# A change to a kernel

A Trainium2 kernel in Tile for eight cores. Each change is traced through the code before it is run; then its result is given, and at the end why.

## The reference

~~~python
import numpy as np
import jax
import jax.numpy as jnp
def _softmax(x, axis=-1):
    return jax.nn.softmax(x, axis=axis)
def _gelu(x):
    return jax.nn.gelu(x, approximate=True)
def _silu(x):
    return jax.nn.silu(x)
def _sigmoid(x):
    return jax.nn.sigmoid(x)
def _layernorm(x, axis=-1, eps=1e-05):
    m = jnp.mean(x, axis=axis, keepdims=True)
    v = jnp.var(x, axis=axis, keepdims=True)
    return (x - m) / jnp.sqrt(v + eps)
def _scatter_add(tgt, idx, src, axis=0):
    return tgt.at[idx].add(src)
def _segment_sum(src, seg, n):
    return jax.ops.segment_sum(src, seg, n)
kernel_name = 'mk_seq_postln_d1_jaxref_r2_bc0283'
def setup_float32(seed: int=0):
    np.random.seed(seed)
    _w = jnp.asarray
    def _L0_attn_setup():
        import jax, jax.numpy as jnp
        import numpy as np
        import math
        HIDDEN = 512
        N_HEADS = 16
        HEAD = HIDDEN // N_HEADS
        key = jax.random.key(0)
        k1, k2, k3 = jax.random.split(key, 3)
        encodings = jax.random.normal(k1, (2, 1024, HIDDEN), dtype=jnp.float32)
        W_attn = jax.random.normal(k2, (HIDDEN, 3 * HIDDEN), dtype=jnp.float32) * 0.02
        b_attn = jnp.zeros((3 * HIDDEN,), dtype=jnp.float32)
        W_out = jax.random.normal(k3, (HIDDEN, HIDDEN), dtype=jnp.float32) * 0.02
        b_out = jnp.zeros((HIDDEN,), dtype=jnp.float32)
        return {'encodings': encodings, 'W_attn': W_attn, 'b_attn': b_attn, 'W_out': W_out, 'b_out': b_out}
    _L0_attn_in = _L0_attn_setup()
    def _L0_ffn_setup():
        import jax, jax.numpy as jnp
        import numpy as np
        CAPACITY_FACTOR = 0.5
        key = jax.random.key(0)
        ks = jax.random.split(key, 5)
        B, S, D, F = (4, 2048, 512, 2048)
        scale_in = 1.0 / np.sqrt(D)
        scale_ff = 1.0 / np.sqrt(F)
        return {'hidden_states': jax.random.normal(ks[0], (B, S, D), dtype=jnp.float32), 'w_router': jax.random.normal(ks[1], (D,), dtype=jnp.float32) * scale_in, 'W1': jax.random.normal(ks[2], (D, F), dtype=jnp.float32) * scale_in, 'b1': jnp.zeros((F,), dtype=jnp.float32), 'W2': jax.random.normal(ks[3], (F, D), dtype=jnp.float32) * scale_ff, 'b2': jnp.zeros((D,), dtype=jnp.float32)}
    _L0_ffn_in = _L0_ffn_setup()
    _d = {'L0_attn_encodings': _L0_attn_in['encodings'], 'L0_attn_W_attn': _L0_attn_in['W_attn'], 'L0_attn_b_attn': _L0_attn_in['b_attn'], 'L0_attn_W_out': _L0_attn_in['W_out'], 'L0_attn_b_out': _L0_attn_in['b_out'], 'L0_ffn_w_router': _L0_ffn_in['w_router'], 'L0_ffn_W1': _L0_ffn_in['W1'], 'L0_ffn_b1': _L0_ffn_in['b1'], 'L0_ffn_W2': _L0_ffn_in['W2'], 'L0_ffn_b2': _L0_ffn_in['b2']}
    _x0 = _d['L0_attn_encodings']
    _d['L0_attn_encodings'] = jax.random.normal(jax.random.fold_in(jax.random.key(0), 1), (8, 1024, 512), dtype=_x0.dtype)
    del _x0
    return _d
def reference_float32(L0_attn_encodings, L0_attn_W_attn, L0_attn_b_attn, L0_attn_W_out, L0_attn_b_out, L0_ffn_w_router, L0_ffn_W1, L0_ffn_b1, L0_ffn_W2, L0_ffn_b2):
    def _L0_attn_ref(encodings, W_attn, b_attn, W_out, b_out):
        import jax, jax.numpy as jnp
        import numpy as np
        import math
        HIDDEN = 512
        N_HEADS = 16
        HEAD = HIDDEN // N_HEADS
        b, n, _ = encodings.shape
        qkv = encodings @ W_attn + b_attn
        q, k, v = jnp.split(qkv, 3, axis=-1)
        def to_heads(t):
            return t.reshape(b, n, N_HEADS, HEAD).transpose(0, 2, 1, 3)
        q, k, v = (to_heads(q), to_heads(k), to_heads(v))
        scores = jnp.einsum('bhki,bhqi->bhkq', k, q) / math.sqrt(HEAD)
        mask = jnp.arange(n)[:, None] <= jnp.arange(n)[None, :]
        scores = jnp.where(mask, scores, jnp.float32(-10000.0))
        attn = jax.nn.softmax(scores, axis=2)
        combined = jnp.einsum('bhkq,bhkl->bhql', attn, v)
        out = combined.transpose(0, 2, 1, 3).reshape(b, n, HIDDEN)
        return out @ W_out + b_out
    def _L0_ffn_ref(hidden_states, w_router, W1, b1, W2, b2):
        import jax, jax.numpy as jnp
        import numpy as np
        CAPACITY_FACTOR = 0.5
        B, S, D = hidden_states.shape
        k = int(S * CAPACITY_FACTOR)
        scores = jnp.einsum('bsd,d->bs', hidden_states, w_router)
        top_scores, top_idx = jax.lax.top_k(scores, k)
        weights = jax.nn.sigmoid(top_scores)
        selected = jnp.take_along_axis(hidden_states, top_idx[:, :, None], axis=1)
        h = jax.nn.gelu(jnp.einsum('bkd,df->bkf', selected, W1) + b1)
        processed = jnp.einsum('bkf,fd->bkd', h, W2) + b2
        update = weights[:, :, None] * processed
        def scatter_one(xb, ib, ub):
            return xb.at[ib].add(ub)
        output = jax.vmap(scatter_one)(hidden_states, top_idx, update)
        return output
    x = L0_attn_encodings
    x = _layernorm(x + _L0_attn_ref(x, L0_attn_W_attn, L0_attn_b_attn, L0_attn_W_out, L0_attn_b_out), axis=-1)
    x = _layernorm(x + _L0_ffn_ref(x, L0_ffn_w_router, L0_ffn_W1, L0_ffn_b1, L0_ffn_W2, L0_ffn_b2), axis=-1)
    return x
_drawn_inputs = setup_float32
def setup_float32(seed=0):
    import zlib
    import numpy as np
    out = dict(_drawn_inputs(seed))
    spreads = {'L0_attn_b_attn': (0.0, 0.1),
     'L0_attn_b_out': (0.0, 0.1),
     'L0_ffn_b1': (0.0, 0.513),
     'L0_ffn_b2': (0.0, 0.358)}
    factors = {'L0_attn_W_attn': 2.955}
    for name, (base, spread) in spreads.items():
        noise = np.random.default_rng([zlib.crc32(name.encode()), seed]).standard_normal(out[name].shape)
        drawn = base * np.exp(spread * noise) if base else spread * noise
        out[name] = jnp.asarray(drawn.astype(out[name].dtype))
    for name, factor in factors.items():
        out[name] = (out[name] * factor).astype(out[name].dtype)
    return out
def setup_inputs():
    return {k: jnp.asarray(v).astype(jnp.bfloat16) for k, v in setup_float32(0).items()}
def reference(**inputs):
    out = reference_float32(**{k: v.astype(jnp.float32) for k, v in inputs.items()})
    return jax.tree.map(lambda v: v.astype(jnp.bfloat16), out)
~~~

## The kernel

This version passes the check below.

~~~python
import math
from collections import deque
from contextlib import ExitStack
from concourse import bass, mybir
from concourse.libnrt import CoreAddress, get_dma_mask_from_physical, logical_to_physical_core_id
BF = mybir.dt.bfloat16
F32 = mybir.dt.float32
F16 = mybir.dt.float16
I32 = mybir.dt.int32
U32 = mybir.dt.uint32
AF = mybir.ActivationFunctionType
ALU = mybir.AluOpType
AX = mybir.AxisListType
ENG = mybir.EngineType
P = 128
B, S, D, F = 8, 1024, 512, 2048
H, HD = 16, 32
KD = D // P
NT = S // P
CW = 256
NCH = S // CW
FT = F // P
KSEL = S // 2
NW = KSEL // P
EPS = 1e-5
WIN = [(0, 128), (128, 256), (256, 384), (384, 1024)]
def input_shard_spec():
    return {"L0_attn_encodings": (("core_a", "core_b", "hbm"), None, None)}
def route(arm):
    r = arm.logical % 8
    root = logical_to_physical_core_id(arm.logical - r, arm.node_id_4)
    to = CoreAddress.from_physical(root)
    return r, dict(pid=to.pnc, routing_id=to.rid,
                   dma_engine_mask=get_dma_mask_from_physical(arm.pa.phys, root))
def arrivals(arm):
    root = logical_to_physical_core_id(arm.logical, arm.node_id_4)
    return sum(get_dma_mask_from_physical(
        logical_to_physical_core_id(arm.logical + r, arm.node_id_4), root).bit_count() for r in range(1, 8))
def kernel(tc, ins, outs):
    nc = tc.nc
    x = ins["L0_attn_encodings"]
    wa, ba = ins["L0_attn_W_attn"], ins["L0_attn_b_attn"]
    wo, bo = ins["L0_attn_W_out"], ins["L0_attn_b_out"]
    wr = ins["L0_ffn_w_router"]
    w1, b1 = ins["L0_ffn_W1"], ins["L0_ffn_b1"]
    w2, b2 = ins["L0_ffn_W2"], ins["L0_ffn_b2"]
    out = outs[0]
    groups = [list(range(8))]
    fin = nc.dram_tensor("fin", [S, D], BF)
    x1d = nc.dram_tensor("x1d", [S, D], BF)
    land = nc.dram_tensor("land", [B, S, D], BF)
    es = ExitStack()
    cst = es.enter_context(tc.sbuf_pool(name="cst", bufs=1))
    wrk = es.enter_context(tc.sbuf_pool(name="wrk", bufs=2))
    psS = es.enter_context(tc.psum_pool(name="psS", bufs=3))
    psA = es.enter_context(tc.psum_pool(name="psA", bufs=1))
    psF = es.enter_context(tc.psum_pool(name="psF", bufs=1))
    es_att = ExitStack()
    att = es_att.enter_context(tc.sbuf_pool(name="att", bufs=1))
    ep = es_att.enter_context(tc.sbuf_pool(name="ep", bufs=10))
    def sc(name, shape, dt):
        return cst.tile(shape, dt, name=name)
    def sa(name, shape, dt):
        return att.tile(shape, dt, name=name)
    xn = sa("xn", [P, NT, D], BF)
    xT = sa("xT", [P, KD, S], BF)
    Wa = sa("Wa", [P, KD, 3 * D], BF)
    Wo = sc("Wo", [P, KD, D], BF)
    W1 = sc("W1", [P, KD, F], BF)
    W2 = sc("W2", [P, FT, D], BF)
    QK = sa("QK", [P, 2, KD, S], BF)
    V = sa("V", [P, NT, H, HD + 1], BF)
    x1b = sc("x1b", [P, NT, D], BF)
    xv = x[0].rearrange("(t p) d -> p t d", p=P)
    wav = wa[:, :].rearrange("(k p) n -> p k n", p=P)
    brow = sc("brow", [28, P], BF)
    nc.gpsimd.dma_start(out=brow[0:12, :], in_=ba[:].rearrange("(r c) -> r c", c=P))
    nc.gpsimd.dma_start(out=brow[12:28, :], in_=b1[:].rearrange("(r c) -> r c", c=P))
    nc.sync.dma_start(out=xn[:, 0:2, :], in_=xv[:, 0:2, :])
    for n0 in (0, D, 2 * D, CW, D + CW, 2 * D + CW):
        nc.sync.dma_start(out=Wa[:, :, n0:n0 + CW], in_=wav[:, :, n0:n0 + CW])
    nc.sync.dma_start(out=xn[:, 2:4, :], in_=xv[:, 2:4, :])
    nc.sync.dma_start(out=xn[:, 4:8, :], in_=xv[:, 4:8, :])
    nc.sync.dma_start(out=Wo[:], in_=wo[:, :].rearrange("(k p) n -> p k n", p=P))
    wrb = sc("wrb", [P, D], BF)
    nc.sync.dma_start(out=wrb[:], in_=wr[:].partition_broadcast(P))
    bob = sc("bob", [P, D], BF)
    nc.sync.dma_start(out=bob[:], in_=bo[:].partition_broadcast(P))
    b2b = sc("b2b", [P, D], BF)
    nc.sync.dma_start(out=b2b[:], in_=b2[:].partition_broadcast(P))
    nc.sync.dma_start(out=W1[:], in_=w1[:, :].rearrange("(k p) n -> p k n", p=P))
    nc.sync.dma_start(out=W2[:], in_=w2[:, :].rearrange("(k p) n -> p k n", p=P))
    idb = sc("idb", [P, P], BF)
    nc.vector.memset(idb[:], 1.0)
    nc.gpsimd.affine_select(out=idb[:], in_=idb[:], pattern=[[1, P]], compare_op=ALU.is_equal,
                            fill=0.0, base=0, channel_multiplier=-1)
    idf = sc("idf", [P, P], F32)
    nc.vector.tensor_copy(idf[:], idb[:])
    tri = sc("tri", [P, P], BF)
    nc.vector.memset(tri[:], 1.0)
    nc.gpsimd.affine_select(out=tri[:], in_=tri[:], pattern=[[1, P]], compare_op=ALU.is_gt,
                            fill=0.0, base=0, channel_multiplier=-1)
    ones = sc("ones", [P, P], BF)
    nc.vector.memset(ones[:], 1.0)
    nc.vector.memset(V[:, :, :, HD:HD + 1], 1.0)
    iof = sa("iof", [P, KSEL], F32)
    nc.gpsimd.iota(iof[:], pattern=[[1, KSEL]], base=0, channel_multiplier=0,
                   allow_small_or_imprecise_dtypes=True)
    ioh = sc("ioh", [P, KSEL], F16)
    nc.vector.tensor_copy(ioh[:], iof[:])
    mhalf = sc("mhalf", [P, 2], F32)
    nc.vector.memset(mhalf[:], -0.5)
    pay = sc("pay", [P, NT, 4], BF)
    pidx = sc("pidx", [P, NT, 2], F32)
    nc.gpsimd.iota(pidx[:, :, 0], pattern=[[1, NT]], base=0, channel_multiplier=0,
                   allow_small_or_imprecise_dtypes=True)
    nc.gpsimd.iota(pidx[:, :, 1], pattern=[[0, NT]], base=0, channel_multiplier=1,
                   allow_small_or_imprecise_dtypes=True)
    nc.vector.tensor_copy(pay[:, :, 0:2], pidx[:])
    wsum = sc("wsum", [P, 1], F32)
    nc.vector.reduce_sum(wsum[:], wrb[:], axis=AX.X)
    bias = sc("bias", [P, D], F32)
    bT = sc("bT", [P, 28], F32)
    bTb = sc("bTb", [P, 28], BF)
    R = sc("R", [P, NT, H], F32)
    s_col = sc("s_col", [P, NT], F32)
    s_row = sc("s_row", [P, S], F32)
    C = sc("C", [P, NT, S], BF)
    def load_xT(t, pool=None, tag="f"):
        pt = (pool or psF).tile([P, KD, P], BF, name="ptx", tag=tag)
        for d in range(KD):
            nc.tensor.transpose(pt[:, d, :], xn[:, t, d * P:(d + 1) * P], idb[:])
        nc.vector.tensor_copy(xT[:, :, t * P:(t + 1) * P], pt[:])
    def qk_mm(ps, g, c0):
        for which in range(2):
            for d in range(KD):
                nc.tensor.matmul(ps[:, which * CW:(which + 1) * CW],
                                 Wa[:, d, which * D + g * P: which * D + (g + 1) * P],
                                 xT[:, d, c0:c0 + CW], start=(d == 0), stop=(d == KD - 1))
    def qk_out(ps, g, c0):
        nc.vector.tensor_tensor(QK[:, :, g, c0:c0 + CW], ps.rearrange("p (w c) -> p w c", w=2),
                                bT[:, g:g + 5:4].unsqueeze(2).to_broadcast([P, 2, CW]), ALU.add)
    def qk(g, j):
        ps = psF.tile([P, 512], F32, name="psqm", tag="f")
        qk_mm(ps[:], g, j * CW)
        qk_out(ps[:], g, j * CW)
    def v_mm(ps, t):
        for d in range(KD):
            nc.tensor.matmul(ps, xT[:, d, t * P:(t + 1) * P], Wa[:, d, 2 * D:3 * D],
                             start=(d == 0), stop=(d == KD - 1))
    def vproj(t):
        ps = psF.tile([P, 512], F32, name="psv", tag="f")
        v_mm(ps[:], t)
        nc.vector.tensor_copy(V[:, t, :, 0:HD], ps[:].rearrange("p (h e) -> p h e", h=H))
    scale = 1.0 / math.sqrt(HD)
    E = {}
    def score_unit(j, g, u):
        c0 = j * CW
        diag = u == j
        st = [psS.tile([P, 2, 512], F32, name=f"ps{a}", tag="s") for a in range(2)]
        for kk in range(2):
            kt = 2 * u + kk
            q0 = P if (diag and kk) else 0
            w = CW - q0
            for h in range(4):
                hs = slice(HD * h, HD * (h + 1))
                nc.tensor.matmul(st[h // 2][:, h % 2, kk * CW: kk * CW + w],
                                 QK[hs, 1, g, kt * P:(kt + 1) * P], QK[hs, 0, g, c0 + q0:c0 + CW],
                                 start=True, stop=True)
        n = 384 if diag else 512
        for a in range(2):
            e = ep.tile([P, 2, 512], BF, name="e", tag="e")
            nc.scalar.activation(e[:, :, 0:n], st[a][:, :, 0:n], AF.Exp, scale=scale)
            if diag:
                m = e[:, :, :].rearrange("p h (b c) -> p h b c", c=CW)[:, :, :, 0:P]
                nc.gpsimd.affine_select(out=m, in_=m, pattern=[[0, 2], [0, 2], [1, P]],
                                        compare_op=ALU.is_ge, fill=0.0, base=0, channel_multiplier=-1)
            E[j, g, u, a] = e
    AV = {}
    def av_unit(j, g, u, first, last):
        if first:
            AV[j, g] = psA.tile([P, 2, 4, HD + 1], F32, name="av", tag="a")
        av = AV[j, g]
        todo = [(kk, qi, h) for kk in range(2) for h in range(4) for qi in range(2)
                if not (u == j and kk == 1 and qi == 0)]
        for i, (kk, qi, h) in enumerate(todo):
            off = CW if (u == j and kk == 1) else kk * CW + qi * P
            nc.tensor.matmul(av[:, qi, h, :], E[j, g, u, h // 2][:, h % 2, off:off + P],
                             V[:, 2 * u + kk, 4 * g + h, :], start=(first and i == 0),
                             stop=(last and i == len(todo) - 1), skip_group_check=True)
        if last:
            rl = R[:, 2 * j:2 * j + 2, 4 * g:4 * g + 4]
            nc.vector.reciprocal(rl, av[:, :, :, HD])
            nc.vector.tensor_tensor(
                on[j][:, :, g * P:(g + 1) * P].rearrange("p q (h e) -> p q h e", h=4), av[:, :, :, 0:HD],
                rl.unsqueeze(3).to_broadcast([P, 2, 4, HD]), ALU.mult)
    on, OT, rs, mv, sr = {}, {}, {}, {}, {}
    def o_transpose(j, g):
        pt = psF.tile([P, 2, P], BF, name="pto", tag="f")
        for qi in range(2):
            nc.tensor.transpose(pt[:, qi, :], on[j][:, qi, g * P:(g + 1) * P], idb[:])
        nc.vector.tensor_copy(OT[j][:, g, :], pt[:].rearrange("p q c -> p (q c)"))
    def out_proj(j, qi):
        if qi == 0:
            mv[j] = wrk.tile([P, 2, 2], F32, name="mv", tag="mv")
            sr[j] = wrk.tile([P, 2], F32, name="sr", tag="sr")
        t = 2 * j + qi
        xr = wrk.tile([P, D], F32, name="xr", tag="xr")
        nc.gpsimd.tensor_tensor(xr[:], xn[:, t, :], bias[:], ALU.add)
        ps = psF.tile([P, 512], F32, name="pso", tag="f")
        for g in range(KD):
            nc.tensor.matmul(ps[:], OT[j][:, g, qi * P:(qi + 1) * P], Wo[:, g, :],
                             start=(g == 0), stop=(g == KD - 1))
        r = wrk.tile([P, D], F32, name="r", tag="r", bufs=4)
        rs[j, qi] = r
        nc.vector.tensor_tensor(r[:], ps[:], xr[:], ALU.add)
        st = wrk.tile([P, 6], F32, name="st", tag="st")
        nc.vector.bn_stats(st[:], r[:])
        nc.vector.bn_aggr(mv[j][:, qi, :], st[:])
        junk = wrk.tile([P, D], F32, name="junk", tag="junk", bufs=1)
        nc.vector.scalar_tensor_tensor(junk[:], r[:], 1.0, wrb[:], ALU.mult, ALU.mult,
                                       accum_out=sr[j][:, qi:qi + 1])
        if qi == 1:
            norm(j)
    finr = fin[:, :].rearrange("(t p) d -> p t d", p=P)
    x1r = x1d[:, :].rearrange("(t p) d -> p t d", p=P)
    def norm(j):
        mean, var = mv[j][:, :, 0], mv[j][:, :, 1]
        t1 = wrk.tile([P, 2], F32, name="t1", tag="t1")
        rstd = wrk.tile([P, 2], F32, name="rstd", tag="rstd")
        nb = wrk.tile([P, 2], F32, name="nb", tag="nb")
        nc.vector.tensor_scalar(t1[:], var, EPS, None, ALU.add)
        nc.gpsimd.tensor_tensor(rstd[:], t1[:], mhalf[:], ALU.pow)
        nc.vector.tensor_scalar(nb[:], mean, wsum[:], None, ALU.mult)
        nc.vector.tensor_tensor(sr[j][:], sr[j][:], nb[:], ALU.subtract)
        nc.vector.tensor_tensor(sr[j][:], sr[j][:], rstd[:], ALU.mult)
        nc.vector.tensor_scalar(s_col[:, 2 * j:2 * j + 2], sr[j][:], 3e38, -3e38, ALU.min, ALU.max)
        for qi in range(2):
            nc.vector.tensor_scalar(x1b[:, 2 * j + qi, :], rs[j, qi][:], mean[:, qi:qi + 1],
                                    rstd[:, qi:qi + 1], ALU.subtract, ALU.mult)
        nc.sync.dma_start(out=x1r[:, 2 * j:2 * j + 2, :], in_=x1b[:, 2 * j:2 * j + 2, :])
        a = wrk.tile([P, 2], F32, name="a", tag="a")
        t2 = wrk.tile([P, 2], F32, name="t2", tag="t2")
        base = wrk.tile([P, 2, D], BF, name="base", tag="base")
        nc.gpsimd.tensor_tensor(t2[:], rstd[:], rstd[:], ALU.mult)
        nc.gpsimd.tensor_tensor(t2[:], t2[:], var, ALU.mult)
        nc.gpsimd.tensor_scalar(t2[:], t2[:], EPS / 4, None, ALU.add)
        nc.gpsimd.tensor_tensor(t2[:], t2[:], mhalf[:], ALU.pow)
        nc.gpsimd.tensor_tensor(a[:], t2[:], rstd[:], ALU.mult)
        nb2 = wrk.tile([P, 2], F32, name="nb2", tag="nb2")
        nc.gpsimd.tensor_tensor(nb2[:], mean, a[:], ALU.mult)
        nc.gpsimd.tensor_scalar(nb2[:], nb2[:], -1.0, None, ALU.mult)
        for qi in range(2):
            nc.gpsimd.tensor_scalar(base[:, qi, :], rs[j, qi][:], a[:, qi:qi + 1], nb2[:, qi:qi + 1],
                                    ALU.mult, ALU.add)
        nc.sync.dma_start(out=finr[:, 2 * j:2 * j + 2, :], in_=base[:])
    def compare(j):
        pr = psF.tile([P, 2, P], F32, name="psr", tag="f")
        for qi in range(2):
            nc.tensor.transpose(pr[:, qi, :], s_col[:, 2 * j + qi:2 * j + qi + 1].to_broadcast([P, P]), idf[:])
        c0 = j * CW
        nc.vector.tensor_copy(s_row[:, c0:c0 + CW], pr[:].rearrange("p q c -> p (q c)"))
        for u in range(2 * j + 2):
            su = s_col[:, u:u + 1]
            if u < 2 * j:
                nc.vector.tensor_scalar(C[:, u, c0:c0 + CW], s_row[:, c0:c0 + CW], su, None, ALU.is_le)
                continue
            if u > 0:
                nc.vector.tensor_scalar(C[:, u, 0:u * P], s_row[:, 0:u * P], su, None, ALU.is_lt)
            dg = s_row[:, u * P:(u + 1) * P]
            dd = C[:, u, u * P:(u + 1) * P]
            nc.vector.scalar_tensor_tensor(dd, dg, su, tri[:], ALU.is_le, ALU.mult)
            nc.vector.scalar_tensor_tensor(dd, dg, su, dd, ALU.is_lt, ALU.max)
            if u == 2 * j:
                nc.vector.tensor_scalar(C[:, u, (u + 1) * P:(u + 2) * P], s_row[:, (u + 1) * P:(u + 2) * P],
                                        su, None, ALU.is_le)
    def setup():
        pb = psF.tile([P, 512], F32, name="psb", tag="f")
        for g in range(KD):
            nc.tensor.matmul(pb[:], bTb[:, 8 + g:9 + g].to_broadcast([P, P]), Wo[:, g, :],
                             start=(g == 0), stop=(g == KD - 1))
        nc.vector.tensor_tensor(bias[:], pb[:], bob[:], ALU.add)
    units = [(j, g, u) for j in range(NCH) for g in range(KD) for u in [j] + list(range(j))]
    with es, tc.manual_schedule(engines={ENG.PE}):
        pt = psF.tile([P, 28], BF, name="ptb", tag="f")
        nc.tensor.transpose(pt[:], brow[:], idb[0:28, 0:28])
        nc.vector.tensor_copy(bT[:], pt[:])
        nc.vector.tensor_copy(bTb[:], pt[:])
        for t in range(2):
            load_xT(t, psA, "a") if t else load_xT(t)
        for gp in range(2):
            ps = psS.tile([P, 2, 512], F32, name="psq", tag="s")
            for b in range(2):
                qk_mm(ps[:, b, :], 2 * gp + b, 0)
            for b in range(2):
                qk_out(ps[:, b, :], 2 * gp + b, 0)
            if gp == 0:
                score_unit(*units[0])
        for t in range(2):
            vproj(t)
        must, extra = deque(), deque()
        for j in range(NCH):
            on[j] = wrk.tile([P, 2, D], BF, name="on", tag="on")
            OT[j] = wrk.tile([P, KD, CW], BF, name="OT", tag="OT")
            n_here = (j + 1) * KD
            if j + 1 < NCH:
                for t in (2 * j + 2, 2 * j + 3):
                    must.append(lambda t=t: load_xT(t))
                for g in range(KD):
                    must.append(lambda g=g, j=j: qk(g, j + 1))
                    if g < 2:
                        must.append(lambda t=2 * j + 2 + g: vproj(t))
            if j == 0:
                must.append(setup)
            for i in range(n_here):
                n = sum((k + 1) * KD for k in range(j)) + i
                if n + 1 < len(units):
                    score_unit(*units[n + 1])
                for _ in range(-(-len(must) // max(1, n_here - 1 - i))):
                    if must:
                        must.popleft()()
                for _ in range(2):
                    if extra and extra[0][0] <= n:
                        extra.popleft()[1]()
                if n >= 1:
                    pj, pg, pu = units[n - 1]
                    last = units[n][:2] != (pj, pg)
                    av_unit(pj, pg, pu, pu == pj, last)
                    if last:
                        extra.append((n + 1, lambda j=pj, g=pg: o_transpose(j, g)))
                        if pg == KD - 1:
                            for qi in range(2):
                                extra.append((n + 2 + qi, lambda j=pj, qi=qi: out_proj(j, qi)))
                            extra.append((n + 6, lambda j=pj: compare(j)))
        av_unit(*units[-1], units[-1][2] == units[-1][0], True)
        while extra:
            extra.popleft()[1]()
        o_transpose(NCH - 1, KD - 1)
        for qi in range(2):
            out_proj(NCH - 1, qi)
        compare(NCH - 1)
        es_att.close()
        gt = sc("gt", [P, NT], F32)
        nc.scalar.activation(gt[:], s_col[:], AF.Tanh, scale=0.5)
        nc.vector.tensor_scalar(gt[:], gt[:], 0.25, 0.25, ALU.mult, ALU.add)
        nc.vector.tensor_copy(pay[:, :, 2], gt[:])
        nc.vector.tensor_tensor(pay[:, :, 3], gt[:], pay[:, :, 2], ALU.subtract)
        rp = psF.tile([P, NT], F32, name="rp", tag="f")
        for i in range(NT):
            for u in range(NT):
                nc.tensor.matmul(rp[:, i:i + 1], C[:, u, i * P:(i + 1) * P], ones[:, 0:1],
                                 start=(u == 0), stop=(u == NT - 1))
        sel = sc("sel", [P, NT], BF)
        nc.vector.tensor_scalar(sel[:], rp[:], float(KSEL), None, ALU.is_lt)
        pp_ = psA.tile([P, NT], F32, name="pp_", tag="a")
        nc.tensor.matmul(pp_[:], tri[:], sel[:], start=True, stop=False)
        for t in range(NT - 1):
            nc.tensor.matmul(pp_[:, t + 1:], ones[:], sel[:, t:t + 1].to_broadcast([P, NT - 1 - t]),
                             start=False, stop=(t == NT - 2))
        place = sc("place", [P, NT], F32)
        nc.vector.scalar_tensor_tensor(place[:], sel[:], -4096.0, pp_[:], ALU.mult, ALU.add)
        nc.vector.tensor_scalar(place[:], place[:], 4096.0, None, ALU.add)
        PM = C[:, :, 0:KSEL]
        ffn = es.enter_context(tc.sbuf_pool(name="ffn", bufs=2))
        def onehot(w):
            for t in range(NT):
                nc.vector.tensor_scalar(PM[:, t, w * P:(w + 1) * P], ioh[:, w * P:(w + 1) * P],
                                        place[:, t:t + 1], None, ALU.is_equal)
        info = {}
        def fetch(w):
            ws = slice(w * P, (w + 1) * P)
            pp = psF.tile([P, 4], F32, name="pp", tag="f")
            for t in range(NT):
                nc.tensor.matmul(pp[:], PM[:, t, ws], pay[:, t, :], start=(t == 0), stop=(t == NT - 1))
            pl = ffn.tile([P, 4], F32, name="pl", tag="pl", bufs=NW)
            nc.vector.tensor_copy(pl[:], pp[:])
            gate = ffn.tile([P, 1], F32, name="gate", tag="gate", bufs=NW)
            nc.vector.tensor_tensor(gate[:], pl[:, 2:3], pl[:, 3:4], ALU.add)
            idx = ffn.tile([P, 1], I32, name="idx", tag="idx", bufs=NW)
            nc.vector.scalar_tensor_tensor(idx[:], pl[:, 0:1], float(P), pl[:, 1:2], ALU.mult, ALU.add)
            xs = ffn.tile([P, D], BF, name="xs", tag="xs", bufs=NW)
            nc.gpsimd.indirect_dma_start(
                out=xs[:], out_offset=None, in_=x1d[:, :],
                in_offset=bass.IndirectOffsetOnAxis(ap=idx[:].bitcast(U32), axis=0))
            info[w] = gate, idx, xs
        def rows_T(w):
            xsT = ffn.tile([P, KD, P], BF, name="xsT", tag="xsT")
            if w == 0:
                pt = psA.tile([P, KD, P], F32, name="ptg", tag="a")
                for d in range(KD):
                    for t in range(NT):
                        nc.tensor.matmul(pt[:, d, :], x1b[:, t, d * P:(d + 1) * P], PM[:, t, 0:P],
                                         start=(t == 0), stop=(t == NT - 1))
            else:
                pt = psF.tile([P, KD, P], BF, name="ptg", tag="f")
                for d in range(KD):
                    nc.tensor.transpose(pt[:, d, :], info[w][2][:, d * P:(d + 1) * P], idb[:])
            nc.vector.tensor_copy(xsT[:], pt[:])
            return xsT
        hT = {}
        def up(w, xsT):
            hT[w] = ffn.tile([P, FT, P], BF, name="hT", tag="hT")
            for f8 in range(2):
                hp = psS.tile([P, 2, 512], F32, name="hp", tag="s")
                for ff in range(8):
                    f = f8 * 8 + ff
                    o = hp[:, ff // 4, (ff % 4) * P:(ff % 4 + 1) * P]
                    for d in range(KD):
                        nc.tensor.matmul(o, W1[:, d, f * P:(f + 1) * P], xsT[:, d, :],
                                         start=(d == 0), stop=(d == KD - 1))
                for ff in range(8):
                    f = f8 * 8 + ff
                    o = hp[:, ff // 4, (ff % 4) * P:(ff % 4 + 1) * P]
                    nc.scalar.activation(hT[w][:, f, :], o, AF.Gelu_apprx_tanh, bias=bT[:, 12 + f:13 + f])
        def down(w):
            gate, idx, xs = info[w]
            xb = ffn.tile([P, D], F32, name="xb", tag="xb")
            nc.vector.scalar_tensor_tensor(xb[:], b2b[:], gate[:], xs[:], ALU.mult, ALU.add)
            yp = psA.tile([P, 512], F32, name="yp", tag="a")
            for f in range(FT):
                nc.tensor.matmul(yp[:], hT[w][:, f, :], W2[:, f, :], start=(f == 0), stop=(f == FT - 1))
            u_ = ffn.tile([P, D], F32, name="u_", tag="u_")
            nc.vector.scalar_tensor_tensor(u_[:], yp[:], gate[:], xb[:], ALU.mult, ALU.add)
            st = ffn.tile([P, 6], F32, name="st2", tag="st")
            mv2 = ffn.tile([P, 2], F32, name="mv2", tag="mv2")
            nc.vector.bn_stats(st[:], u_[:])
            nc.vector.bn_aggr(mv2[:], st[:])
            t1 = ffn.tile([P, 1], F32, name="t12", tag="t12")
            nc.vector.tensor_scalar(t1[:], mv2[:, 1:2], EPS / 4, None, ALU.add)
            nc.gpsimd.tensor_tensor(t1[:], t1[:], mhalf[:, 0:1], ALU.pow)
            yb = ffn.tile([P, D], BF, name="yb", tag="yb")
            nc.vector.tensor_scalar(yb[:], u_[:], mv2[:, 0:1], t1[:], ALU.subtract, ALU.mult)
            nc.gpsimd.indirect_dma_start(
                out=fin[:, :], out_offset=bass.IndirectOffsetOnAxis(ap=idx[:].bitcast(U32), axis=0),
                in_=yb[:], in_offset=None)
            a, b = WIN[w]
            for arm in tc.SwitchCoreId([ENG.Pool, ENG.SP], n=128):
                r, to = route(arm)
                if r:
                    cc.remote_dma(land[r, a:b, :], fin[a:b, :], remote_sem=cc.sems[w], **to)
                    continue
                nc.sync.dma_start(out=out[0, a:b, :], in_=fin[a:b, :])
                if w == 0:
                    cc.wait_entry_barrier(synchronizes=[land[:, :, :]])
                cc.wait_inc(cc.sems[w], arrivals(arm), acquire=[land[:, :, :]])
                nc.sync.dma_start(out=out[1:, a:b, :], in_=land[1:, a:b, :])
        with tc.collective(replica_groups=groups, shared_outs=[land[:, :, :]], sems=NW) as cc:
            onehot(0)
            xT0 = rows_T(0)
            fetch(0)
            for w in range(1, NW):
                onehot(w)
                fetch(w)
            up(0, xT0)
            for w in range(1, NW):
                up(w, rows_T(w))
                down(w - 1)
            down(NW - 1)
~~~

## The check

Each version is built for the chip and then run in the instruction-level simulator with its race detector on. The run must end, and the outputs must be finite and agree with the reference within bounds. A version can fail by a data race, a semaphore race, a deadlock, NaN or inf, wrong values, a read of memory that it has not written, or a refusal by the build. The simulator fills memory that was never written with NaN and refuses most reads of bytes that still belong to an earlier tile. Tile gives a tile its slot at its first write; tiles of one tag take their slots in the order in which the code first writes them, while other ready work may be reordered; a deadlock over slots is found when the kernel is built. The race detector takes semaphore waits and drains, with what follows from them, as order. Queue order serves between TensorE's matmuls and transposes, except in the row-tile case below; on another engine it does not order a compute instruction's write after an earlier compute instruction's read, whatever the distance. It also counts as data races, when nothing orders them, two engines on one PSUM bank and 32-partition quadrant, reads included; two matmuls from different row tiles of one tiling mode into one bank and quadrant; and two Pool instructions in which different Q7 cores both read or both write the same 16 partitions, the cores being counted from each operand's start partition. A wait on an engine's compute instruction covers its earlier compute instructions. Most reads of SBUF or PSUM bytes last written under another tensor's name are refused, padding included.

## Change 1, to the kernel above

~~~diff
--- before.py
+++ after.py
@@ -73,12 +73,19 @@
     x1b = sc("x1b", [P, NT, D], BF)
     xv = x[0].rearrange("(t p) d -> p t d", p=P)
     wav = wa[:, :].rearrange("(k p) n -> p k n", p=P)
-    brow = sc("brow", [28, P], BF)
-    nc.gpsimd.dma_start(out=brow[0:12, :], in_=ba[:].rearrange("(r c) -> r c", c=P))
-    nc.gpsimd.dma_start(out=brow[12:28, :], in_=b1[:].rearrange("(r c) -> r c", c=P))
+    brow = sc("brow", [32, P], BF)
+    warm = sc("warm", [P, 512], BF)
+    nc.vector.memset(warm[:], 0.0)
+    def load_wa(n0):
+        nc.sync.dma_start(out=Wa[:, :, n0:n0 + CW], in_=wav[:, :, n0:n0 + CW])
     nc.sync.dma_start(out=xn[:, 0:2, :], in_=xv[:, 0:2, :])
-    for n0 in (0, D, 2 * D, CW, D + CW, 2 * D + CW):
-        nc.sync.dma_start(out=Wa[:, :, n0:n0 + CW], in_=wav[:, :, n0:n0 + CW])
+    load_wa(0)
+    load_wa(D)
+    nc.scalar.dma_start(out=brow[0:12, :], in_=ba[:].rearrange("(r c) -> r c", c=P))
+    nc.scalar.dma_start(out=brow[12:28, :], in_=b1[:].rearrange("(r c) -> r c", c=P))
+    nc.scalar.dma_start(out=brow[28:32, :], in_=wr[:].rearrange("(r c) -> r c", c=P))
+    for n0 in (CW, D + CW, 2 * D, 2 * D + CW):
+        load_wa(n0)
     nc.sync.dma_start(out=xn[:, 2:4, :], in_=xv[:, 2:4, :])
     nc.sync.dma_start(out=xn[:, 4:8, :], in_=xv[:, 4:8, :])
     nc.sync.dma_start(out=Wo[:], in_=wo[:, :].rearrange("(k p) n -> p k n", p=P))
@@ -107,7 +114,7 @@
     nc.gpsimd.iota(iof[:], pattern=[[1, KSEL]], base=0, channel_multiplier=0,
                    allow_small_or_imprecise_dtypes=True)
     ioh = sc("ioh", [P, KSEL], F16)
-    nc.vector.tensor_copy(ioh[:], iof[:])
+    nc.vector.tensor_scalar(ioh[:], iof[:], -1024.0, None, ALU.add)
     mhalf = sc("mhalf", [P, 2], F32)
     nc.vector.memset(mhalf[:], -0.5)
     pay = sc("pay", [P, NT, 4], BF)
@@ -117,20 +124,31 @@
     nc.gpsimd.iota(pidx[:, :, 1], pattern=[[0, NT]], base=0, channel_multiplier=1,
                    allow_small_or_imprecise_dtypes=True)
     nc.vector.tensor_copy(pay[:, :, 0:2], pidx[:])
-    wsum = sc("wsum", [P, 1], F32)
-    nc.vector.reduce_sum(wsum[:], wrb[:], axis=AX.X)
+    nwsum = sc("nwsum", [P, 1], F32)
+    cb = sc("cb", [P, 1], F32)
+    wow = sc("wow", [P, KD], F32)
+    wow3 = sc("wow3", [P, KD, 3], BF)
     bias = sc("bias", [P, D], F32)
-    bT = sc("bT", [P, 28], F32)
-    bTb = sc("bTb", [P, 28], BF)
+    bT = sc("bT", [P, 32], F32)
+    bTb = sc("bTb", [P, 32], BF)
     R = sc("R", [P, NT, H], F32)
     s_col = sc("s_col", [P, NT], F32)
     s_row = sc("s_row", [P, S], F32)
-    C = sc("C", [P, NT, S], BF)
-    def load_xT(t, pool=None, tag="f"):
-        pt = (pool or psF).tile([P, KD, P], BF, name="ptx", tag=tag)
-        for d in range(KD):
-            nc.tensor.transpose(pt[:, d, :], xn[:, t, d * P:(d + 1) * P], idb[:])
-        nc.vector.tensor_copy(xT[:, :, t * P:(t + 1) * P], pt[:])
+    C = sc("C", [P, NT, CW], BF)
+    cnt = sc("cnt", [P, NT], F32)
+    rank = sc("rank", [P, NT], F32)
+    PM = sc("PM", [P, NT, KSEL], BF)
+    def load_xT(t, n, eng):
+        pt = psS.tile([P, n, KD, P], BF, name="ptx", tag="s")
+        for i in range(n):
+            for d in range(KD):
+                nc.tensor.transpose(pt[:, i, d, :], xn[:, t + i, d * P:(d + 1) * P], idb[:])
+        for i in range(n):
+            dst = xT[:, :, (t + i) * P:(t + i + 1) * P]
+            if eng[i]:
+                nc.scalar.copy(dst, pt[:, i])
+            else:
+                nc.vector.tensor_copy(dst, pt[:, i])
     def qk_mm(ps, g, c0):
         for which in range(2):
             for d in range(KD):
@@ -152,6 +170,18 @@
         ps = psF.tile([P, 512], F32, name="psv", tag="f")
         v_mm(ps[:], t)
         nc.vector.tensor_copy(V[:, t, :, 0:HD], ps[:].rearrange("p (h e) -> p h e", h=H))
+    def qk2(gp, j):
+        ps = psS.tile([P, 2, 512], F32, name="psq", tag="s")
+        for b in range(2):
+            qk_mm(ps[:, b, :], 2 * gp + b, j * CW)
+        for b in range(2):
+            qk_out(ps[:, b, :], 2 * gp + b, j * CW)
+    def v2(t):
+        ps = psS.tile([P, 2, 512], F32, name="psv2", tag="s")
+        for b in range(2):
+            v_mm(ps[:, b, :], t + b)
+        nc.scalar.copy(V[:, t, :, 0:HD], ps[:, 0, :].rearrange("p (h e) -> p h e", h=H))
+        nc.vector.tensor_copy(V[:, t + 1, :, 0:HD], ps[:, 1, :].rearrange("p (h e) -> p h e", h=H))
     scale = 1.0 / math.sqrt(HD)
     E = {}
     def score_unit(j, g, u):
@@ -195,33 +225,41 @@
                 on[j][:, :, g * P:(g + 1) * P].rearrange("p q (h e) -> p q h e", h=4), av[:, :, :, 0:HD],
                 rl.unsqueeze(3).to_broadcast([P, 2, 4, HD]), ALU.mult)
     on, OT, rs, mv, sr = {}, {}, {}, {}, {}
-    def o_transpose(j, g):
-        pt = psF.tile([P, 2, P], BF, name="pto", tag="f")
-        for qi in range(2):
-            nc.tensor.transpose(pt[:, qi, :], on[j][:, qi, g * P:(g + 1) * P], idb[:])
-        nc.vector.tensor_copy(OT[j][:, g, :], pt[:].rearrange("p q c -> p (q c)"))
-    def out_proj(j, qi):
+    def o_transpose(j):
+        pt = psF.tile([P, KD, 2, P], BF, name="pto", tag="f")
+        for g in range(KD):
+            for qi in range(2):
+                nc.tensor.transpose(pt[:, g, qi, :], on[j][:, qi, g * P:(g + 1) * P], idb[:])
+        nc.vector.tensor_copy(OT[j][:].rearrange("p g c -> p (g c)"), pt[:].rearrange("p g q c -> p (g q c)"))
+    def out_proj(j, qi, ps=None):
         if qi == 0:
             mv[j] = wrk.tile([P, 2, 2], F32, name="mv", tag="mv")
-            sr[j] = wrk.tile([P, 2], F32, name="sr", tag="sr")
         t = 2 * j + qi
+        if ps is None:
+            ps = psF.tile([P, 512], F32, name="pso", tag="f")[:]
         xr = wrk.tile([P, D], F32, name="xr", tag="xr")
         nc.gpsimd.tensor_tensor(xr[:], xn[:, t, :], bias[:], ALU.add)
-        ps = psF.tile([P, 512], F32, name="pso", tag="f")
         for g in range(KD):
-            nc.tensor.matmul(ps[:], OT[j][:, g, qi * P:(qi + 1) * P], Wo[:, g, :],
+            nc.tensor.matmul(ps, OT[j][:, g, qi * P:(qi + 1) * P], Wo[:, g, :],
                              start=(g == 0), stop=(g == KD - 1))
         r = wrk.tile([P, D], F32, name="r", tag="r", bufs=4)
         rs[j, qi] = r
-        nc.vector.tensor_tensor(r[:], ps[:], xr[:], ALU.add)
+        nc.vector.tensor_tensor(r[:], ps, xr[:], ALU.add)
         st = wrk.tile([P, 6], F32, name="st", tag="st")
         nc.vector.bn_stats(st[:], r[:])
         nc.vector.bn_aggr(mv[j][:, qi, :], st[:])
-        junk = wrk.tile([P, D], F32, name="junk", tag="junk", bufs=1)
-        nc.vector.scalar_tensor_tensor(junk[:], r[:], 1.0, wrb[:], ALU.mult, ALU.mult,
-                                       accum_out=sr[j][:, qi:qi + 1])
-        if qi == 1:
-            norm(j)
+    def raw_scores(j):
+        ps = psF.tile([P, 2, 4], F32, name="pss", tag="f")
+        for qi in range(2):
+            t = 2 * j + qi
+            for g in range(KD):
+                nc.tensor.matmul(ps[:, qi, 0:3], OT[j][:, g, qi * P:(qi + 1) * P], wow3[:, g, :],
+                                 start=(g == 0), stop=(g == KD - 1))
+            for d in range(KD):
+                nc.tensor.matmul(ps[:, qi, 3:4], xT[:, d, t * P:(t + 1) * P], bTb[:, 28 + d:29 + d],
+                                 start=(d == 0), stop=(d == KD - 1))
+        sr[j] = wrk.tile([P, 2], F32, name="sr", tag="sr")
+        nc.vector.reduce_sum(sr[j][:], ps[:], axis=AX.X)
     finr = fin[:, :].rearrange("(t p) d -> p t d", p=P)
     x1r = x1d[:, :].rearrange("(t p) d -> p t d", p=P)
     def norm(j):
@@ -231,10 +269,8 @@
         nb = wrk.tile([P, 2], F32, name="nb", tag="nb")
         nc.vector.tensor_scalar(t1[:], var, EPS, None, ALU.add)
         nc.gpsimd.tensor_tensor(rstd[:], t1[:], mhalf[:], ALU.pow)
-        nc.vector.tensor_scalar(nb[:], mean, wsum[:], None, ALU.mult)
-        nc.vector.tensor_tensor(sr[j][:], sr[j][:], nb[:], ALU.subtract)
-        nc.vector.tensor_tensor(sr[j][:], sr[j][:], rstd[:], ALU.mult)
-        nc.vector.tensor_scalar(s_col[:, 2 * j:2 * j + 2], sr[j][:], 3e38, -3e38, ALU.min, ALU.max)
+        nc.vector.scalar_tensor_tensor(nb[:], mean, nwsum[:], sr[j][:], ALU.mult, ALU.add)
+        nc.vector.scalar_tensor_tensor(s_col[:, 2 * j:2 * j + 2], nb[:], cb[:], rstd[:], ALU.add, ALU.mult)
         for qi in range(2):
             nc.vector.tensor_scalar(x1b[:, 2 * j + qi, :], rs[j, qi][:], mean[:, qi:qi + 1],
                                     rstd[:, qi:qi + 1], ALU.subtract, ALU.mult)
@@ -258,114 +294,126 @@
         pr = psF.tile([P, 2, P], F32, name="psr", tag="f")
         for qi in range(2):
             nc.tensor.transpose(pr[:, qi, :], s_col[:, 2 * j + qi:2 * j + qi + 1].to_broadcast([P, P]), idf[:])
-        c0 = j * CW
-        nc.vector.tensor_copy(s_row[:, c0:c0 + CW], pr[:].rearrange("p q c -> p (q c)"))
-        for u in range(2 * j + 2):
-            su = s_col[:, u:u + 1]
-            if u < 2 * j:
-                nc.vector.tensor_scalar(C[:, u, c0:c0 + CW], s_row[:, c0:c0 + CW], su, None, ALU.is_le)
-                continue
-            if u > 0:
-                nc.vector.tensor_scalar(C[:, u, 0:u * P], s_row[:, 0:u * P], su, None, ALU.is_lt)
-            dg = s_row[:, u * P:(u + 1) * P]
-            dd = C[:, u, u * P:(u + 1) * P]
-            nc.vector.scalar_tensor_tensor(dd, dg, su, tri[:], ALU.is_le, ALU.mult)
-            nc.vector.scalar_tensor_tensor(dd, dg, su, dd, ALU.is_lt, ALU.max)
-            if u == 2 * j:
-                nc.vector.tensor_scalar(C[:, u, (u + 1) * P:(u + 2) * P], s_row[:, (u + 1) * P:(u + 2) * P],
-                                        su, None, ALU.is_le)
+        prf = pr[:].rearrange("p q c -> p (q c)")
+        a, b = 2 * j, 2 * j + 1
+        nc.vector.tensor_scalar(C[:, a, P:], pr[:, 1, :], s_col[:, a:a + 1], None, ALU.is_le, ALU.add,
+                                accum_out=cnt[:, a:a + 1])
+        for i, u in enumerate((a, b)):
+            dd = C[:, u, i * P:(i + 1) * P]
+            nc.vector.scalar_tensor_tensor(dd, pr[:, i, :], s_col[:, u:u + 1], tri[:], ALU.is_le, ALU.mult)
+            nc.vector.scalar_tensor_tensor(dd, pr[:, i, :], s_col[:, u:u + 1], dd, ALU.is_lt, ALU.max)
+        for u in range(2 * j):
+            nc.vector.tensor_scalar(C[:, u, :], prf, s_col[:, u:u + 1], None, ALU.is_le, ALU.add,
+                                    accum_out=cnt[:, u:u + 1])
+    def ranks(j):
+        a, b = 2 * j, 2 * j + 1
+        rp = psF.tile([P, 2], F32, name="rp", tag="f")
+        for i in range(2):
+            us = [a + k for k in range(i + 1)] + list(range(a))
+            for n, u in enumerate(us):
+                nc.tensor.matmul(rp[:, i:i + 1], C[:, u, i * P:(i + 1) * P], ones[:, 0:1],
+                                 start=(n == 0), stop=(n == len(us) - 1))
+        if a:
+            nc.vector.scalar_tensor_tensor(rank[:, 0:a], rank[:, 0:a], float(2 * P), cnt[:, 0:a],
+                                           ALU.add, ALU.subtract)
+        nc.vector.scalar_tensor_tensor(rank[:, a:b], rp[:, 0:1], float(P), cnt[:, a:b], ALU.add, ALU.subtract)
+        nc.vector.tensor_copy(rank[:, b:b + 1], rp[:, 1:2])
     def setup():
         pb = psF.tile([P, 512], F32, name="psb", tag="f")
         for g in range(KD):
             nc.tensor.matmul(pb[:], bTb[:, 8 + g:9 + g].to_broadcast([P, P]), Wo[:, g, :],
                              start=(g == 0), stop=(g == KD - 1))
         nc.vector.tensor_tensor(bias[:], pb[:], bob[:], ALU.add)
+        nc.vector.reduce_sum(nwsum[:], wrb[:], axis=AX.X)
+        nc.vector.tensor_scalar(nwsum[:], nwsum[:], -1.0, None, ALU.mult)
+        junk = wrk.tile([P, D], F32, name="junk", tag="junk", bufs=1)
+        nc.vector.scalar_tensor_tensor(junk[:], bias[:], 1.0, wrb[:], ALU.mult, ALU.mult, accum_out=cb[:])
+        for g in range(KD):
+            nc.vector.scalar_tensor_tensor(junk[:], Wo[:, g, :], 1.0, wrb[:], ALU.mult, ALU.mult,
+                                           accum_out=wow[:, g:g + 1])
+        for i in range(3):
+            nc.vector.tensor_copy(wow3[:, :, i], wow[:])
+            if i < 2:
+                nc.vector.tensor_tensor(wow[:], wow[:], wow3[:, :, i], ALU.subtract)
     units = [(j, g, u) for j in range(NCH) for g in range(KD) for u in [j] + list(range(j))]
     with es, tc.manual_schedule(engines={ENG.PE}):
-        pt = psF.tile([P, 28], BF, name="ptb", tag="f")
-        nc.tensor.transpose(pt[:], brow[:], idb[0:28, 0:28])
+        wp = psF.tile([P, 512], F32, name="wp", tag="f")
+        for _ in range(8):
+            nc.tensor.matmul(wp[:], warm[:, 0:P], warm[:], start=True, stop=True)
+        load_xT(0, 2, (0, 1))
+        pt = psA.tile([P, 32], BF, name="ptb", tag="a")
+        nc.tensor.transpose(pt[:], brow[:], idb[0:32, 0:32])
         nc.vector.tensor_copy(bT[:], pt[:])
         nc.vector.tensor_copy(bTb[:], pt[:])
-        for t in range(2):
-            load_xT(t, psA, "a") if t else load_xT(t)
-        for gp in range(2):
-            ps = psS.tile([P, 2, 512], F32, name="psq", tag="s")
-            for b in range(2):
-                qk_mm(ps[:, b, :], 2 * gp + b, 0)
-            for b in range(2):
-                qk_out(ps[:, b, :], 2 * gp + b, 0)
-            if gp == 0:
-                score_unit(*units[0])
-        for t in range(2):
-            vproj(t)
-        must, extra = deque(), deque()
         for j in range(NCH):
             on[j] = wrk.tile([P, 2, D], BF, name="on", tag="on")
             OT[j] = wrk.tile([P, KD, CW], BF, name="OT", tag="OT")
-            n_here = (j + 1) * KD
-            if j + 1 < NCH:
-                for t in (2 * j + 2, 2 * j + 3):
-                    must.append(lambda t=t: load_xT(t))
-                for g in range(KD):
-                    must.append(lambda g=g, j=j: qk(g, j + 1))
-                    if g < 2:
-                        must.append(lambda t=2 * j + 2 + g: vproj(t))
-            if j == 0:
-                must.append(setup)
-            for i in range(n_here):
-                n = sum((k + 1) * KD for k in range(j)) + i
-                if n + 1 < len(units):
-                    score_unit(*units[n + 1])
-                for _ in range(-(-len(must) // max(1, n_here - 1 - i))):
-                    if must:
-                        must.popleft()()
-                for _ in range(2):
-                    if extra and extra[0][0] <= n:
-                        extra.popleft()[1]()
-                if n >= 1:
-                    pj, pg, pu = units[n - 1]
-                    last = units[n][:2] != (pj, pg)
-                    av_unit(pj, pg, pu, pu == pj, last)
-                    if last:
-                        extra.append((n + 1, lambda j=pj, g=pg: o_transpose(j, g)))
-                        if pg == KD - 1:
-                            for qi in range(2):
-                                extra.append((n + 2 + qi, lambda j=pj, qi=qi: out_proj(j, qi)))
-                            extra.append((n + 6, lambda j=pj: compare(j)))
+        qk2(0, 0)
+        qk2(1, 0)
+        score_unit(*units[0])
+        v2(0)
+        score_unit(*units[1])
+        load_xT(2, 2, (0, 1))
+        av_unit(0, 0, 0, True, True)
+        score_unit(*units[2])
+        qk2(0, 1)
+        av_unit(0, 1, 0, True, True)
+        score_unit(*units[3])
+        qk2(1, 1)
+        av_unit(0, 2, 0, True, True)
+        load_xT(4, 4, (0, 1, 0, 1))
+        fill = {1: [setup, lambda: o_transpose(0)], 2: [], 3: []}
+        for j in (2, 3):
+            for g in range(KD):
+                fill[j - 1].append(lambda g=g, j=j: qk(g, j))
+            for t in (2 * j, 2 * j + 1):
+                fill[j - 1].append(lambda t=t: vproj(t))
+        def post(j):
+            return [lambda: out_proj(j, 0), lambda: out_proj(j, 1), lambda: raw_scores(j), lambda: norm(j),
+                    lambda: None, lambda: compare(j), lambda: ranks(j)]
+        fill[2] += [lambda: o_transpose(1)] + post(0)
+        fill[3] += [lambda: o_transpose(2)] + post(1) + post(2)
+        v2(2)
+        for n in range(3, len(units)):
+            j, g, u = units[n]
+            if n + 1 < len(units):
+                score_unit(*units[n + 1])
+            if j:
+                left = len([1 for k in units[n:] if k[0] == j])
+                for _ in range(-(-len(fill[j]) // left)):
+                    if fill[j]:
+                        fill[j].pop(0)()
+            pj, pg, pu = units[n - 1]
+            if n > 3:
+                av_unit(pj, pg, pu, pu == pj, units[n][:2] != (pj, pg))
         av_unit(*units[-1], units[-1][2] == units[-1][0], True)
-        while extra:
-            extra.popleft()[1]()
-        o_transpose(NCH - 1, KD - 1)
+        o_transpose(NCH - 1)
+        pso = psS.tile([P, 2, 512], F32, name="pso3", tag="s")
+        raw_scores(NCH - 1)
         for qi in range(2):
-            out_proj(NCH - 1, qi)
+            out_proj(NCH - 1, qi, pso[:, qi, :])
+        norm(NCH - 1)
         compare(NCH - 1)
+        ranks(NCH - 1)
         es_att.close()
         gt = sc("gt", [P, NT], F32)
         nc.scalar.activation(gt[:], s_col[:], AF.Tanh, scale=0.5)
         nc.vector.tensor_scalar(gt[:], gt[:], 0.25, 0.25, ALU.mult, ALU.add)
         nc.vector.tensor_copy(pay[:, :, 2], gt[:])
         nc.vector.tensor_tensor(pay[:, :, 3], gt[:], pay[:, :, 2], ALU.subtract)
-        rp = psF.tile([P, NT], F32, name="rp", tag="f")
-        for i in range(NT):
-            for u in range(NT):
-                nc.tensor.matmul(rp[:, i:i + 1], C[:, u, i * P:(i + 1) * P], ones[:, 0:1],
-                                 start=(u == 0), stop=(u == NT - 1))
         sel = sc("sel", [P, NT], BF)
-        nc.vector.tensor_scalar(sel[:], rp[:], float(KSEL), None, ALU.is_lt)
+        nc.vector.tensor_scalar(sel[:], rank[:], float(KSEL), None, ALU.is_lt)
         pp_ = psA.tile([P, NT], F32, name="pp_", tag="a")
         nc.tensor.matmul(pp_[:], tri[:], sel[:], start=True, stop=False)
         for t in range(NT - 1):
             nc.tensor.matmul(pp_[:, t + 1:], ones[:], sel[:, t:t + 1].to_broadcast([P, NT - 1 - t]),
                              start=False, stop=(t == NT - 2))
-        place = sc("place", [P, NT], F32)
-        nc.vector.scalar_tensor_tensor(place[:], sel[:], -4096.0, pp_[:], ALU.mult, ALU.add)
-        nc.vector.tensor_scalar(place[:], place[:], 4096.0, None, ALU.add)
-        PM = C[:, :, 0:KSEL]
+        place = sc("place", [P, NT], F16)
+        nc.vector.scalar_tensor_tensor(place[:], sel[:], -1024.0, pp_[:], ALU.mult, ALU.add)
         ffn = es.enter_context(tc.sbuf_pool(name="ffn", bufs=2))
-        def onehot(w):
-            for t in range(NT):
-                nc.vector.tensor_scalar(PM[:, t, w * P:(w + 1) * P], ioh[:, w * P:(w + 1) * P],
-                                        place[:, t:t + 1], None, ALU.is_equal)
+        def onehot(a, b):
+            nc.vector.tensor_tensor(PM[:, :, a:b], ioh[:, a:b].unsqueeze(1).to_broadcast([P, NT, b - a]),
+                                    place[:].unsqueeze(2).to_broadcast([P, NT, b - a]), ALU.is_equal)
         info = {}
         def fetch(w):
             ws = slice(w * P, (w + 1) * P)
@@ -445,11 +493,11 @@
                 cc.wait_inc(cc.sems[w], arrivals(arm), acquire=[land[:, :, :]])
                 nc.sync.dma_start(out=out[1:, a:b, :], in_=land[1:, a:b, :])
         with tc.collective(replica_groups=groups, shared_outs=[land[:, :, :]], sems=NW) as cc:
-            onehot(0)
+            onehot(0, P)
             xT0 = rows_T(0)
             fetch(0)
+            onehot(P, KSEL)
             for w in range(1, NW):
-                onehot(w)
                 fetch(w)
             up(0, xT0)
             for w in range(1, NW):
~~~

### Trace

1. The diff, in order.
 - Load hunk: `brow` grows to [32, P]; `warm` [P, 512] is new; bias rows move to the ACT DMA queue and a load of `wr` rows is added there; the `Wa` pieces are reordered.
 - Constants: `ioh` becomes iota − 1024; `nwsum`, `cb`, `wow`, `wow3`, `cnt`, `rank` and `PM` are new; `bT` and `bTb` get 32 columns; `C` shrinks to [P, NT, CW].
 - `load_xT` takes n tiles in tag "s"; `qk2` and `v2` use tag "s".
 - `o_transpose(j)` does all four g at once; `out_proj` may take a given PSUM slice; `raw_scores` is new; `norm` changes its score arithmetic.
 - `compare` reads PSUM directly and accumulates `cnt`; `ranks` is new; `setup` grows.
 - The main loop is rewritten around the `fill` lists; the tail uses `rank`, an F16 `place` and a wide `onehot`.

2. `brow`. Rows 0:12, 12:28 and 28:32 are written by three DMAs, so all 32 partitions are covered before `nc.tensor.transpose(pt[:], brow[:], idb[0:32, 0:32])`. The output is BF like the input. `warm` is memset before the eight matmuls, whose result nobody reads. Closed.

3. PSUM sizes. `ptx` with n = 4 is 4·4·128·2 = 4096 B, equal to the `[P, 2, 512]` F32 slot of tag "s"; each 256 B transpose stays in one bank. With n = 2 it is 2048 B. `pto` is 4·2·128·2 = 2048 B, one bank. The pools hold 3·2 + 1 + 1 = 8 banks, as before. Closed.

4. Can the transposes of `load_xT(4, 4, ...)` read `xn` early? `xn` tiles 4 to 7 come from a DMA with the same tensor name, so Tile's tracking puts a wait there. In `load_xT`, ACT and DVE alternate over one tile; Tile serializes same-bank accesses by two engines within a tensor. Closed.

5. `C` coverage for j = 1: a = 2, b = 3. The first line writes C[:, 2, 128:256]; the diagonal loop writes C[:, 2, 0:128] and C[:, 3, 128:256]; u = 0, 1 get all 256 columns. In `ranks(1)`, i = 0 uses us = [2, 0, 1] at columns 0:128, and i = 1 uses [2, 3, 0, 1] at 128:256. C[:, 3, 0:128] is not read in `ranks(1)`. At j = 0 the lists are [0] and [0, 1]. All written.

6. `cnt` and `rank`. `ranks(0)` reads cnt[:, 0:1], written in `compare(0)`; rank[:, 0:2] is then set. `ranks(1)` reads cnt[:, 0:2], written by the u loop, and cnt[:, 2:3]. Adding 256 − cnt counts the later columns that beat an earlier row. Closed.

7. `place`: a selected row holds its position − 1024, from −1024 to −513, exact in F16, and `ioh` holds −1024 to −513. An unselected row holds pp ≥ 0, so it never matches. Closed.

8. `raw_scores` writes ps[:, qi, 0:3] and ps[:, qi, 3:4], eight columns in all, each group finished before the next starts, and reads `wow3`, written in `setup`. The score is (attn·wow + x·wr + cb − mean·sum(wr))·rstd, which agrees with the old form. Closed.

9. The loop. Is every `fill` item run after its inputs? `units` has 4, 8, 12 and 16 entries: j = 0 is 0–3, j = 1 is 4–11, j = 2 is 12–23, j = 3 is 24–39. Each trip does `score_unit(*units[n + 1])`, then the `fill[j].pop(0)()` calls, then `av_unit(pj, pg, pu, ...)` for units[n − 1]. So the last av unit of block j − 1 runs in the first trip of block j, after that trip's fill.

10. First block, j = 1: fill[1] is setup, o_transpose(0), four qk, two vproj = 8 over 8 trips. n = 4 runs `setup`, then av of units[3] = (0, 3, 0), which writes on[0][:, :, 384:512]. n = 5 runs o_transpose(0). In order.

11. Middle, j = 2: fill[2] is four qk, two vproj, o_transpose(1), seven of post(0) = 14 over 12 trips. n = 12 pops 2, n = 13 pops 2, then one per trip: n = 14 and 15 are vproj, n = 16 is o_transpose(1). Av of units[11] ran at n = 12. In order.

12. Last block, j = 3: fill[3] starts as [] because the `for j in (2, 3)` loop appends to fill[1] and fill[2] only. Then `fill[3] += [lambda: o_transpose(2)] + post(1) + post(2)` makes 1 + 7 + 7 = 15 items. At n = 24, left = 16 and −(−15 // 16) = 1, so o_transpose(2) is popped first, in that very trip. Only after it comes av_unit for units[23] = (2, 3, 1) with last = True, which does the write of `on[j][:, :, g * P:(g + 1) * P]` for j = 2, g = 3.

13. What does that transpose read? It loops over all g, so it reads on[2][:, qi, 384:512]. The only writer of those columns is the av unit of step 12, traced later. Tile derives dependencies from the order of the code: the later write becomes a write-after-read against this transpose and gives no wait in the needed direction. PE is also under `manual_schedule`, so the av matmuls of units[23] stay behind these transposes.

14. What do the bytes hold? Tag "on" has bufs=2, so on[2] takes the slot of on[0] at its first write (g = 0). Columns 384:512 still carry on[0]'s data, under on[0]'s name. The simulator refuses such a read.

15. Could a deadlock over slots come earlier? `pto` needs psF, freed by a DVE copy; the open `av` tile sits in psA and does not need psF. on[2] was first written after o_transpose(0) released on[0]. OT[2] needs OT[0] released; its readers out_proj(0) and raw_scores(0) ran in fill[2]. The `e` tag holds units n − 1 to n + 1, six of ten. No cycle appears.

16. Operand rules: the new DVE operands pair one PSUM tensor with SBUF ones, the Pool lines keep to SBUF, and `accum_out` targets are F32. Nothing on these lines calls for a refusal.

17. Weighing: the read in steps 12–14 is fixed by the code order and holds on every schedule. The forecast is a refused read of on[2]'s g = 3 columns, still holding on[0]; were it let through, the values of block 2 would be wrong, but the refusal is met first.

Verdict before the run: it reads memory that it has not written, or goes out of bounds (chance of passing: 3 in 100).

### Result

The version gave wrong values.

~~~text
AssertionError: relative error 6.242019e-02 > 2e-2
assert 0.06242019392802498 < 0.02
~~~

## Trying a fix

Step 12 found the fault: `o_transpose(2)` is popped at n = 24, before the av unit of units[23]. The stale but finite `on[0]` columns of step 13 were not refused; they give relative error 6.242019e-02, above 2e-2. One idle item first supplies the order.

~~~diff
--- before.py
+++ after.py
@@ -373,5 +373,5 @@
                     lambda: None, lambda: compare(j), lambda: ranks(j)]
         fill[2] += [lambda: o_transpose(1)] + post(0)
-        fill[3] += [lambda: o_transpose(2)] + post(1) + post(2)
+        fill[3] += [lambda: None, lambda: o_transpose(2)] + post(1) + post(2)
         v2(2)
         for n in range(3, len(units)):
~~~

`fill[3]` now has 16 items over 16 trips, one each: the idle item runs at n = 24, then units[23] writes `on[2]`, and `o_transpose(2)` follows at n = 25. `ranks(2)` lands at n = 39, still before the tail. Blocks 0 and 1 already transpose after their last av unit. No tile or byte is added, and the slots keep their order of release. The remaining risk is a second value fault in the new rank counting. Chance of passing: 91 in 100.

The patched version passed the check.

The pass confirms the order fault: the patch cures it with one idle item that puts `o_transpose(2)` at n = 25, after the write of units[23] at n = 24. It keeps every part of the change and moves block 1's and block 2's post items one trip later. The stale `on[0]` data is named in step 14, not in "step 13". The patched version was not run on a chip.

## Why change 1 failed

The order of the code decides: Tile takes its dependencies from the traced order, so a write traced after a read only waits for that read, and `manual_schedule` keeps PE in that order. The earlier passing kernel called or queued each `o_transpose(j, g)` only after the last `av_unit` of its (j, g). A chip would be harmed too, because the code itself reads before it writes.

The trace in hindsight. Steps 12 and 13 reached the cause; step 14 chose the wrong symptom, and step 17 and the verdict repeated it. Step 14 said the columns "still carry on[0]'s data, under on[0]'s name. The simulator refuses such a read." That assumed `on[0]` and `on[2]` count as different names. The printed line is `on[j] = wrk.tile([P, 2, D], BF, name="on", tag="on")`: every block passes the same `name=`, tag and shape, but each call allocates a tile of its own. The check's rule speaks of most reads of bytes last written under another tensor's name, not of all, and this read was let through. By then `on[2]` had also taken the slot through its g = 0 write, but nothing had yet written its columns 384:512.

Old finite data then flows through, as step 17 put second: "were it let through, the values of block 2 would be wrong". That branch should have ranked first. The fill counts of steps 10 to 12, 8, 14 and 15 items, hold, and the patched version's pass bears out the order they gave.

To carry over. When per-part reads are merged into one read of the whole tile and rescheduled, check that every part's write is traced before it. If one is not and the slot is reused, weigh finite stale values beside a refusal: most such reads are refused, not all.
